# A change to a kernel

A Trainium2 kernel in raw Bass. Each change is traced through the code before it is run; then its result is given, and at the end why.

## The inputs

From the reference program:

~~~python
kernel_name = 'mk_perceiver_d2_seqx_r8_4fb63a'
~~~

The reference program's inputs, by name, type and shape:

~~~text
x: float32 [4, 128, 128]
ctx_1024: float32 [4, 2048, 128]
mask_BxS2_bk1: bool [4, 2048]
L0_xattn_Wq: float32 [128, 128]
L0_xattn_bq: float32 [128]
L0_xattn_Wk: float32 [128, 128]
L0_xattn_bk: float32 [128]
L0_xattn_Wv: float32 [128, 128]
L0_xattn_bv: float32 [128]
L0_xattn_Wo: float32 [128, 128]
L0_xattn_bo: float32 [128]
L0_attn_ln_w: float32 [128]
L0_attn_ln_b: float32 [128]
L0_attn_qkv_w: float32 [384, 128]
L0_attn_qkv_b: float32 [384]
L0_attn_out_w: float32 [128, 128]
L0_attn_out_b: float32 [128]
L0_ffn_wqkv: float32 [2, 128, 1536]
L0_ffn_q_scale: float32 [2, 64]
L0_ffn_k_scale: float32 [2, 64]
L0_ffn_wo: float32 [2, 512, 128]
L0_ffn_ln_g: float32 [2, 128]
L0_ffn_ln_b: float32 [2, 128]
L0_ffn_w1: float32 [2, 128, 682]
L0_ffn_b1: float32 [2, 682]
L0_ffn_w2: float32 [2, 341, 128]
L0_ffn_b2: float32 [2, 128]
L1_xattn_Wq: float32 [128, 128]
L1_xattn_bq: float32 [128]
L1_xattn_Wk: float32 [128, 128]
L1_xattn_bk: float32 [128]
L1_xattn_Wv: float32 [128, 128]
L1_xattn_bv: float32 [128]
L1_xattn_Wo: float32 [128, 128]
L1_xattn_bo: float32 [128]
L1_attn_W_spin: float32 [128, 128]
L1_attn_b_spin: float32 [128]
L1_attn_W_global: float32 [128, 128]
L1_attn_W_J: float32 [128, 128]
L1_attn_beta: float32 [1]
L1_ffn_gate_w: float32 [128, 8]
L1_ffn_sh_gate: float32 [128, 256]
L1_ffn_sh_up: float32 [128, 256]
L1_ffn_sh_down: float32 [256, 128]
L1_ffn_rt_gate: float32 [8, 128, 256]
L1_ffn_rt_up: float32 [8, 128, 256]
L1_ffn_rt_down: float32 [8, 256, 128]
~~~

## The kernel

This version passes the check below. Parts that the changes do not touch are left out, as marked.

~~~python
import concourse.bass as bass
from concourse import mybir
from contextlib import ExitStack
F32 = mybir.dt.float32
BF16 = mybir.dt.bfloat16
U8 = mybir.dt.uint8
ALU = mybir.AluOpType
ACT = mybir.ActivationFunctionType
AX = mybir.AxisListType
P = 128
B = 4
D = 128
H = 16
HD = D // H
CTX = 2048
TILES = CTX // P
PAIRS = H // 2
QUADS = H // 4
BANK = 512
# ... lines 20 to 32 stand in the diff
HID = 341
HT = (128, 128, 85)
E = 8
EI = 256
def spread(ap, axis, n):
    shape = list(ap.shape)
    assert shape[axis] == 1
    shape[axis] = n
    return ap.broadcast_to(shape)
def perceiver(nc, a, out):
    ctx = ExitStack()
    with ctx:
        def sb(name, shape, dt=F32):
            return ctx.enter_context(nc.sbuf_tensor(name, shape, dt))
        sems, loads = {}, {}
        def sem(name):
            if name not in sems:
                sems[name] = ctx.enter_context(nc.semaphore(name))
            return sems[name]
        NORMS = ("xattn0", "a0", "a1", "f0", "g0", "g1", "xattn1", "s1", "m1")
        APART = {"norm_ready": ("f0",), "normT_psum": ("a0", "f0"), "normT_ready": ("a0", "f0")}
        def nth(signal, tag):
            return [t for t in NORMS if t not in APART.get(signal, ())].index(tag) + 1
# ... lines 56 to 58 left out
        ctx_in = sb("ctx_in", [P, TILES, D])
        ctxT = sb("ctxT", [P, CTX])
        k_part = [sb(f"k_part{i}", [P, CTX], BF16) for i in range(3)]
        k_rest = sb("k_rest", [P, CTX])
        kstack = sb("kstack", [P, 2, PAIRS, CTX], BF16)
        vones = sb("vones", [P, TILES, H, VW])
        qstack = sb("qstack", [P, PAIRS, 2, B, P], BF16)
        q_part = [sb(f"q_part{i}", [P, B * P], BF16) for i in range(3)]
        row_init = sb("row_init", [P, BANK], BF16)
        probs = sb("probs", [P, 4, 4, P])
        sums = sb("sums", [P, P])
# ... lines 70 to 107 left out
        mask_u8 = sb("mask_u8", [P, B * CTX // P], U8)
        mask_bias = sb("mask_bias", [P, B * CTX // P], BF16)
# ... lines 110 to 119 left out
        xres = sb("xres", [P, B, D])
        ytmp = sb("ytmp", [P, B, D])
# ... lines 122 to 128 stand in the diff
                n *= s
            lo = scratch_at[0]
            scratch_at[0] += n
            assert scratch_at[0] <= PAIRS * CTX
# ... lines 133 to 140 stand in the diff
        k_dram = nc.dram_tensor("k_dram", (3, P, CTX), BF16, kind="Internal").ap()
        m_dram = nc.dram_tensor("m_dram", (B, CTX), BF16, kind="Internal").ap()
        q_dram = nc.dram_tensor("q_dram", (3, P, B * P), BF16, kind="Internal").ap()
# ... lines 144 to 146 left out
        a_qkv = carve(B, 3 * D)
        a_sq = carve(B, 2 * D)
        a_ss = sb("a_ss", [P, B, 2 * H])
# ... lines 150 to 170 stand in the diff
        f_act = f_qk[0].rearrange("p (a n) -> p a n", a=2), f_qk[1].rearrange("p (a n) -> p a n", a=2)
        f_act = [f_act[0][:, 0, :], f_act[0][:, 1, :], f_act[1][:, 0, :]]
# ... lines 173 to 176 left out
        f_qs = sb("f_qs", [P, B, FH])
        f_max = sb("f_max", [P, FH])
# ... lines 179 to 190 stand in the diff
        s_probs = carve(B, P)
        s_probsT = carve(B, P)
        s_meanrows = carve(B, P)
        m_xs = carve(B, D)
        m_xsT = carve(B, P)
        m_xe = [carve(B, P) for _ in range(2)]
        m_silu = [carve(B * P) for _ in range(3)]
        m_act = [carve(B, P) for _ in range(3)]
# ... lines 199 to 218 left out
        def pe_self_attention(pe, transposes):
# ... lines 220 to 230 left out
            def scores(u):
# ... lines 232 to 238 left out
                for c in range(2):
                    lo = 8 * half + 4 * c
# ... lines 241 to 243 left out
            def weigh(u):
                b, half = u // 2, u % 2
                pe.wait_ge(sem("a_exp_ready"), u + 1)
                if half == 0:
                    pe.wait_ge(sem("a_v_ready"), b + 2)
                    if b:
                        pe.wait_ge(sem("a_sums_ready"), b)
                for i in range(8):
                    h = 8 * half + i
                    last = pe.matmul(ps[32 * (h % 4):32 * (h % 4) + VW, OB, h // 4 * P:(h // 4 + 1) * P],
                                     a_v[:, b, h, :], a_probs[u % 2][:, i, :], start=True, stop=True)
                last.then_inc(sem("a_probs_used"), 1)
# ... lines 256 to 274 left out
        def pe_local_attention(pe, transposes, l):
# ... lines 276 to 286 left out
            def qk_rows(b):
# ... lines 288 to 291 left out
                for i in range(2):
                    for t in range(4):
                        lo = i * INNER + t * P
# ... lines 295 to 311 left out
            def weigh(b):
                pe.wait_ge(sem("f_probsTa_ready"), n + b + 1)
                pe.wait_ge(sem("f_probsTb_ready"), n + b + 1)
                if b:
                    pe.wait_ge(sem("f_oT_ready"), n + b)
                for h in range(FH):
                    last = pe.matmul(ps[FD * (h % 2):FD * (h % 2) + FD, OB, h // 2 * P:(h // 2 + 1) * P],
                                     f_v[b][:, h * FD:(h + 1) * FD], f_probsT[:, h, :], start=True, stop=True)
                last.then_inc(sem("f_o_psum"), 1)
# ... lines 321 to 342 left out
        def pe_gated(pe, transposes, l):
# ... lines 344 to 348 left out
            for m in range(3):
                for ag in range(2):
                    lo = ag * HID + m * P
# ... lines 352 to 367 left out
        def pe_middle1(pe, transposes):
# ... lines 369 to 404 left out
            def gate_and_up(k):
# ... lines 406 to 410 left out
                wg, wu, _ = unit_weights(k)
                src = flat(m_xe[e % 2][:, :, :] if e < E else xnT[:, :, :])
                pe.matmul(ps[:, 2 + 2 * (k % 3), :], wg, src, start=True, stop=True)
                pe.matmul(ps[:, 3 + 2 * (k % 3), :], wu, src, start=True, stop=True).then_inc(sem("m_gu_psum"), 1)
# ... lines 415 to 431 left out
        def act_middle0(act, copy):
# ... lines 433 to 438 left out
            for b in range(B):
                act.wait_ge(sem("a_qkv_ready"), b + 1)
# ... lines 441 to 446 stand in the diff
                act.wait_ge(sem("a_scores_psum"), u + 1)
# ... lines 448 to 450 left out
                act.activation(flat(a_probs[u % 2][:, :, :]), ps[:, bank:bank + 2, :].rearrange("p a c -> p (a c)"),
                               ACT.Exp, scale=HD ** 0.5).then_inc(sem("a_exp_ready"), 1)
                if u % 2:
# ... lines 454 to 457 left out
                    copy(a_sums[:, :, :], rows_from(OB)).then_inc(sem("a_sums_ready"), 1)
            act.wait_ge(sem("a_attnT_psum"), 1)
            copy(xnT[:, :, :], rows_from(XB)).then_inc(sem("a_attnT_ready"), 1)
            act.wait_ge(sem("w_f0"), loads["w_f0"])
            for l in range(2):
                n = l * B
                act.wait_ge(sem("f_yT_psum"), l + 1)
                copy(hT[0:64, :, :], rows_from(XB)[0:64])
                copy(hT[64:P, :, 1:P], rows_from(XB)[64:P, :, 0:P - 1]).then_inc(sem("f_hT_ready"), 1)
                for b in range(B):
# ... lines 468 to 473 left out
                    copy(f_v[b], ps[:, 4 + b % 2, :]).then_inc(sem("f_v_ready"), 1)
                act.wait_ge(sem("f_ss_ready"), n + B)
                act.activation(f_norm[:, :, :], f_ss[:, :, :], ACT.Sqrt).then_inc(sem("f_norm_ready"), 1)
                def q_rows(b):
# ... lines 478 to 480 left out
                    copy(f_qT[:, :, :], ps[:, 0, :].rearrange("p (t q) -> p t q", t=4)).then_inc(sem("f_qT_ready"), 1)
                q_rows(0)
                for b in range(B):
# ... lines 484 to 496 left out
                    copy(flat(f_probsT[:, 0:4, :]), ps[:, 4, :]).then_inc(sem("f_probsTa_ready"), 1)
# ... lines 498 to 500 left out
                    copy(f_oT[:, :, :], ps[:, OB, :].rearrange("p (t q) -> p t q", t=4)).then_inc(sem("f_oT_ready"), 1)
# ... lines 502 to 508 left out
        def act_middle1(act, copy):
# ... lines 510 to 512 left out
            copy(xnT[:, :, :], rows_from(XB)).then_inc(sem("normT_ready"), 1)
# ... lines 514 to 517 left out
            copy(s_eT[:, :, :], rows_from(2)).then_inc(sem("s_eT_ready"), 1)
# ... lines 519 to 524 left out
            copy(s_probsT[:, :, :], rows_from(XB)).then_inc(sem("s_probsT_ready"), 1)
# ... lines 526 to 528 left out
            copy(xnT[:, :, :], rows_from(XB)).then_inc(sem("normT_ready"), 1)
# ... lines 530 to 532 left out
            copy(m_xsT[:, :, :], rows_from(2)).then_inc(sem("m_xsT_ready"), 1)
# ... lines 534 to 540 left out
        def dve_middle0(dve, link, norm):
# ... lines 542 to 556 left out
            for b in range(B):
                dve.tensor_tensor(a_qk[:, b, :].rearrange("p (h d) -> p h d", d=HD),
                                  a_qkv[:, b, 0:2 * D].rearrange("p (h d) -> p h d", d=HD),
                                  wide(a_inv[:, b, :], HD), ALU.mult).then_inc(sem("a_qk_ready"), 1)
# ... lines 561 to 567 left out
            for b in range(B):
# ... lines 569 to 574 left out
                dve.tensor_tensor(attn_tok[:, b, :].rearrange("p (h d) -> p h d", d=HD), sumsT[:, :, 0:HD],
                                  wide(a_rden[:, :], HD), ALU.mult).then_inc(sem("a_attended"), 1)
# ... lines 577 to 583 left out
            for l in range(2):
                n = l * B
                for b in range(B):
# ... lines 587 to 591 left out
                    for i in range(2):
                        src = ps[:, 2 * (b % 2) + i, :].rearrange("p (h d) -> p h d", h=FH)
# ... lines 594 to 755 left out
        FREED_BY = {"T": "ctxT_ready", "K": "k_rest_ready", "V": "v_ready", "M": "max_taken"}
        @block.sync
        def _(sp):
            def load(dst, src, name):
                sp.dma_start(dst, src).then_inc(sem(name), 16)
# ... lines 761 to 763 left out
            def rows(ap):
                return spread(ap.rearrange("(a n) -> a n", a=1), 0, P)
            def load_context(b):
                src = a["ctx"][bass.ds(b, 1), :, :].rearrange("o (t p) d -> p (o t) d", p=P)
                for half in (slice(0, P // 2), slice(P // 2, P)):
                    sp.dma_start(ctx_in[half, :, :], src[half]).then_inc(sem("ctx_in_ready"), 16)
            def stack_queries(l):
                for i in range(3):
                    sp.wait_ge(sem(f"q_part{i}_ready"), l + 1)
                    if l and i == 0:
                        sp.wait_ge(sem("qstack_ready"), 192)
                    sp.dma_start(q_dram[i], q_part[i][:, :]).then_inc(sem("q_stored"), 16)
                sp.wait_ge(sem("q_stored"), 48 * (l + 1))
# ... lines 777 to 810 stand in the diff
                load(wout0[:, :], a["L0_attn_out_wT"], "w_a0")
# ... lines 812 to 824 left out
                for l in range(2):
# ... lines 826 to 833 left out
                    for ag in range(2):
                        for m in range(3):
                            lo = ag * HID + m * P
                            load(b1f[0:HT[m], l, ag, m:m + 1], col(a["L0_ffn_b1"][l, lo:lo + HT[m]]), "w_f0")
# ... lines 838 to 844 left out
                load(erank[:, :, :], spread(a["c_erank"].rearrange("(a b) e -> a b e", a=1), 0, P), "w_m1")
# ... lines 846 to 848 left out
            for l in range(2):
# ... lines 850 to 853 left out
                load(bx[l]["v"][:, :], rows(a[f"L{l}_xattn_bv"]), f"w_x{l}")
# ... lines 855 to 872 stand in the diff
                      .then_inc(sem("mask_stored"), 16)
                with sp.Fori(0, B - 1) as b:
                    sp.wait_ge(sem("ctxT_psum"), b * 2 + (2 * n0 + 2))
                    load_context(b + 1)
                    nxt_parity = sp.snap((b + 1) % 2)
                    if l:
                        sp.wait_ge(sem("k_part0_ready"), b * 2 + (2 * n0 + 4))
                        stack_mask(b + 1, nxt_parity)
                    stack_keys(b + (n0 + 1), nxt_parity)
# ... lines 882 to 888 stand in the diff
            load(sh_gate_up[:, 0, :], a["L1_ffn_sh_gate"], "w_e")
            load(sh_gate_up[:, 1, :], a["L1_ffn_sh_up"], "w_e")
            load(sh_down[:, :, :], a["L1_ffn_sh_down"].rearrange("(t k) n -> k t n", k=P), "w_e")
            sp.wait_ge(sem("out_ready"), 1)
            sp.dma_start(out.rearrange("b s d -> s b d"), xn2[:, :, :]).then_inc(sem("out_stored"), 16)
            sp.wait_ge(sem("out_stored"), 16)
        @block.tensor
        def _(pe):
            def transposes(src, bank, ready, count, name):
                pe.wait_ge(sem(ready), count)
                for b in range(B):
# ... lines 900 to 907 stand in the diff
                for u in range(2):
                    bank = free_pair(prev)
                    if u == 0:
                        pe.wait_ge(sem("ctx_in_ready"), n * 32 + 32)
                    for t in range(8):
# ... lines 913 to 919 stand in the diff
                    pe.wait_ge(sem("ctxT_ready"), n * 2 + (u + 1))
                    for c in range(2):
                        lo = (2 * u + c) * BANK
# ... lines 923 to 1000 stand in the diff
                for b in range(B):
                    last = pe.matmul(ps[:, OB, b * P:(b + 1) * P], xnT[:, b, :], wx[l]["o"][:, :], start=True, stop=True)
                last.then_inc(sem("xo_psum"), 1)
            def cross_attention(l):
                n0 = B * l
                transposes(xn, XB, "norm_ready", nth("norm_ready", f"xattn{l}"), "normT_psum")
# ... lines 1007 to 1045 stand in the diff
            pe.wait_ge(sem("w_x1"), loads["w_x1"])
            pe.wait_ge(sem("consts_ready"), 1)
# ... lines 1048 to 1052 left out
        def _(act):
            def copy(dst, src):
                return act.activation(dst, src, ACT.Copy)
            def context_rows(n, first=False):
                for u in range(2):
                    act.wait_ge(sem("ctxT_psum"), n * 2 + (u + 1))
                    if u == 0 and not first:
                        act.wait_ge(sem("v_psum"), n * 2)
                    copy(ctxT[:, u * 2 * BANK:(u + 1) * 2 * BANK],
                         ps[:, 2 * u:2 * u + 2, :].rearrange("p a c -> p (a c)")).then_inc(sem("ctxT_ready"), 1)
            def keys_high(l, n, first=False):
                for u in range(2):
                    act.wait_ge(sem("k_psum"), n * 2 + (u + 1))
                    if u == 0 and not first:
                        act.wait_ge(sem("k_stored"), n * 48)
                    act.activation(k_part[0][:, u * 2 * BANK:(u + 1) * 2 * BANK],
                                   ps[:, 2 * u:2 * u + 2, :].rearrange("p a c -> p (a c)"),
                                   ACT.Identity, bias=bx[l]["k"][:, :]).then_inc(sem("k_part0_ready"), 1)
            def keys_mid(n, c):
                act.wait_ge(sem("k_rest_ready"), n * 2 + (c // 2 + 1))
                cols = slice(c * BANK, (c + 1) * BANK)
                copy(k_part[1][:, cols], k_rest[:, cols]).then_inc(sem("k_part1_ready"), 1)
            def take_max_rows(n, b, j):
                act.wait_ge(sem("max_rows_psum"), n * 4 + (j + 1))
                for p in range(2):
                    last = copy(qstack[MASK_ROW:KROWS_EXP, 2 * j + p, :, b, :],
# ... lines 1079 to 1119 stand in the diff
            act.wait_ge(sem("w_x1"), loads["w_x1"])
            act.wait_ge(sem("psum_cleared"), 1)
            cross_attention(0)
            act_middle0(act, copy)
            cross_attention(1)
            act_middle1(act, copy)
        @block.vector
        def _(dve):
            chain = [0]
            def link(ins):
                chain[0] += 1
                ins.then_inc(sem("dve_chain"), 1)
                dve.wait_ge(sem("dve_chain"), chain[0])
            def norm(src, dst, tag, link=link):
                for b in range(B):
                    last = dve.bn_stats(stats[:, b, :], src[:, b, :])
# ... lines 1136 to 1146 left out
            def values(l, n):
                for u in range(2):
                    dve.wait_ge(sem("v_psum"), n * 2 + (u + 1))
                    for c in range(2):
                        bias = spread(bx[l]["v"][:, :].rearrange("p (a n) -> p a n", a=1), 1, 4)
                        last = dve.tensor_tensor(
                            vones[:, 8 * u + 4 * c:8 * u + 4 * c + 4, :, 0:HD],
                            ps[:, 2 * u + c, :].rearrange("p (t h d) -> p t h d", t=4, h=H),
                            bias.rearrange("p t (h d) -> p t h d", h=H), ALU.add)
                    last.then_inc(sem("v_ready"), 1)
            def keys_rest(l, n, first=False):
                for u in range(2):
                    dve.wait_ge(sem("k_part0_ready"), n * 2 + (u + 1))
                    if u == 0 and not first:
                        dve.wait_ge(sem("k_part2_ready"), n)
                    cols = slice(u * 2 * BANK, (u + 1) * 2 * BANK)
                    dve.scalar_tensor_tensor(k_rest[:, cols], ps[:, 2 * u:2 * u + 2, :].rearrange("p a c -> p (a c)"),
                                             bx[l]["k"][:, :], k_part[0][:, cols], ALU.add, ALU.subtract)\
                       .then_inc(sem("k_rest_ready"), 1)
            def take_max(n, j, m):
                dve.wait_ge(sem("max_psum"), n * 32 + (8 * j + m + 1))
                bank = 2 * (m % 2)
                dve.reduce_max(max_part[:, m // 2, m % 2:m % 2 + 1],
                               ps[:, bank:bank + 2, :].rearrange("p a c -> p (a c)"), axis=AX.X)\
                   .then_inc(sem("max_taken"), 1)
            def split_max(n, j, link, first=False):
                dve.wait_ge(sem("max_taken"), n * 32 + 8 * (j + 1))
                link(dve.tensor_reduce(neg_max[:, :], max_part[:, :, :], AX.X, ALU.max, negate=True))
                if not (first and j == 0):
                    dve.wait_ge(sem("max_rows_psum"), n * 4 + j)
                link(dve.tensor_copy(neg_split[:, :, 1], neg_max[:, :]))
                link(dve.tensor_tensor(neg_rest[:, :], neg_max[:, :], neg_split[:, :, 1], ALU.subtract))
                link(dve.tensor_copy(neg_split[:, :, 2], neg_rest[:, :]))
                dve.tensor_tensor(neg_split[:, :, 3], neg_rest[:, :], neg_split[:, :, 2], ALU.subtract)\
                   .then_inc(sem("neg_split_ready"), 1)
            def attend(n, b, j, link):
                dve.wait_ge(sem("sumsT_psum"), n * 4 + (j + 1))
                sumsT = ps[:, XB, 0:P].rearrange("p (i w) -> p i w", i=4)
                link(dve.reciprocal(rden[:, :], sumsT[:, :, HD]))
# ... lines 1186 to 1203 stand in the diff
                dve.wait_ge(sem("q_psum"), l + 1)
                link(dve.tensor_scalar(q_rest[0], ps[:, OB, :], bx[l]["q"][:, :], None, ALU.add))
# ... lines 1206 to 1210 left out
                dve.tensor_copy(q_part[1][:, :], q_rest[1]).then_inc(sem("q_part1_ready"), 1)
# ... lines 1212 to 1235 stand in the diff
                dve.tensor_tensor(x[:, :, :], x[:, :, :], ytmp[:, :, :], ALU.add).then_inc(sem(f"x_attended{l}"), 1)
                dve.wait_ge(sem(f"x_attended{l}"), 1)
            dve.memset(ps[:, OB, :], 0.0).then_inc(sem("psum_cleared"), 1)
            link(dve.memset(qstack[:, :, :, :, :].rearrange("p j e b q -> p (j e b q)").bitcast(mybir.dt.uint32), 0))
            ones_bf = qstack[MASK_ROW:MASK_ROW + 1, :, :, :, :].rearrange("p j e b q -> p (j e b q)")
            dve.memset(ones_bf.bitcast(mybir.dt.uint32), 0x3F803F80).then_inc(sem("qstack_cleared"), 1)
            dve.memset(neg_split[:, :, 0], 1.0)
            dve.memset(vones[:, :, :, HD], 1.0)
# ... lines 1244 to 1258 left out
        def _(pool):
# ... lines 1260 to 1266 left out
            def split_keys(n, first=False):
                if not first:
                    pool.wait_ge(sem("k_stored"), n * 48)
                pool.wait_ge(sem("k_part1_ready"), n * 4 + 4)
                alone(pool.tensor_tensor(k_part[2][:, :], k_rest[:, :], k_part[1][:, :], ALU.subtract),
# ... lines 1272 to 1280 stand in the diff
            cross_attention(0)
# ... lines 1282 to 1295 left out
    both = lambda u, v: np.concatenate([u, v], axis=1)
# ... lines 1297 to 1313 left out
    for name, value in inputs.items():
# ... lines 1315 to 1331 left out
~~~

## The check

Each version is built for the chip and then run in the instruction-level simulator with its race detector on. The run must end, and the outputs must be finite and agree with the reference within bounds. A version can fail by a data race, a semaphore race, a deadlock, NaN or inf, wrong values, a read of memory that it has not written, or a refusal by the build. The simulator fills memory that was never written with NaN and refuses most reads of bytes that still belong to an earlier tile. The race detector takes semaphore waits and drains, with what follows from them, as order. Queue order serves between TensorE's matmuls and transposes, except in the row-tile case below; on another engine it does not order a compute instruction's write after an earlier compute instruction's read, whatever the distance. It also counts as data races, when nothing orders them, two engines on one PSUM bank and 32-partition quadrant, reads included; two matmuls from different row tiles of one tiling mode into one bank and quadrant; and two Pool instructions in which different Q7 cores both read or both write the same 16 partitions, the cores being counted from each operand's start partition. A wait on an engine's compute instruction covers its earlier compute instructions. Most reads of SBUF or PSUM bytes last written under another tensor's name are refused, padding included.

## Change 1, to the kernel above

~~~diff
--- before.py
+++ after.py
@@ -20,13 +20,17 @@
 CHUNKS = CTX // BANK
 VW = HD + 1
 STACK = 6 * HD
-PART_K = (0, 0, 1, 1, 2, 0)
-PART_Q = (0, 1, 0, 1, 0, 2)
+PART_K = (0, 0, 0, 1, 1, 2)
+PART_Q = (0, 1, 2, 0, 1, 0)
 MASK_ROW = 2 * STACK
 KROWS_MAX = MASK_ROW + 1
 KROWS_EXP = MASK_ROW + 4
 MASKED = -1.0e25
-MAX_PLAN = (2, 1, 2, 1, 2, 1, 2, 1, 2, 1, 1, 0, 0, 0, 0, 0)
+SLOTS = QUADS * TILES
+AHEAD = 24
+MAX_PLAN = [0, 0, 0] + [2 if t in (4, 8, 12) else 1 for t in range(3, SLOTS)]
+KEYS_MID_AT = (2, 4, 5, 7)
+MAX_ROWS_AT = 12
 FH = 8
 FD = 64
 INNER = FH * FD
@@ -122,7 +126,8 @@
         y = sb("y", [P, B, D])
         q_rest = [t[:, :, :].rearrange("p b d -> p (b d)") for t in (ytmp, xres)]
         scratch = kstack[:, :, :, :].rearrange("p a b c -> p (a b c)").bitcast(F32)
-        scratch_at = [0]
+        HALF = PAIRS * CTX // 2
+        scratch_at = [HALF]
         def carve(*shape):
             n = 1
             for s in shape:
@@ -133,8 +138,6 @@
             v = scratch[:, lo:lo + n]
             if len(shape) == 2:
                 v = v.rearrange("p (a b) -> p a b", a=shape[0])
-            if len(shape) == 3:
-                v = v.rearrange("p (a b c) -> p a b c", a=shape[0], b=shape[1])
             return v
         ps = ctx.enter_context(nc.psum_tensor("ps", [P, 8, BANK], F32))
         E0, OB, XB = 4, 6, 7
@@ -150,21 +153,20 @@
         a_norm = sb("a_norm", [P, B, 2 * H])
         a_inv = sb("a_inv", [P, B, 2 * H])
         a_qk = carve(B, 2 * D)
-        a_v = carve(B, H, VW)
         a_kT = carve(B, P)
         a_qblk = [carve(H, P) for _ in range(2)]
-        a_probs = [carve(8, P) for _ in range(2)]
-        a_sums = carve(4, P)
+        idle = probs[:, :, :, :].rearrange("p a b c -> p (a b c)")
+        a_probs = [idle[:, i * 8 * P:(i + 1) * 8 * P].rearrange("p (a b) -> p a b", a=8) for i in range(2)]
+        a_v = k_rest[:, 0:B * H * VW].rearrange("p (b h w) -> p b h w", b=B, h=H)
+        a_sums = k_rest[:, B * H * VW:B * H * VW + 4 * P].rearrange("p (a b) -> p a b", a=4)
         a_rden = sb("a_rden", [P, H])
-        scratch_at[0] = 0
-        f_sq = [carve(2 * INNER) for _ in range(2)]
+        scratch_at[0] = HALF
+        f_sq = [idle[:, i * 2 * INNER:(i + 1) * 2 * INNER] for i in range(2)]
         f_cos = [carve(2 * INNER) for _ in range(2)]
         f_sin = [carve(2 * INNER) for _ in range(2)]
         f_qk = [carve(2 * INNER) for _ in range(B)]
-        f_v = [carve(INNER) for _ in range(B)]
-        f_qT = carve(4, P)
-        f_kT = carve(4, P)
-        f_oT = carve(4, P)
+        f_v = [k_rest[:, i * INNER:(i + 1) * INNER] for i in range(B)]
+        f_qT, f_kT, f_oT = [ctx_in[:, 4 * i:4 * i + 4, :] for i in range(3)]
         f_probs = f_sq[0].rearrange("p (h k) -> p h k", h=FH)
         f_probsT = f_cos[0].rearrange("p (h k) -> p h k", h=FH)
         f_gelu = [f_sin[0][:, 0:512], f_sin[0][:, 512:1024], f_sin[1][:, 0:512]]
@@ -179,12 +181,11 @@
         f_bias = sb("f_bias", [P, FH])
         f_den = sb("f_den", [P, FH])
         f_rden = sb("f_rden", [P, FH])
-        scratch_at[0] = 0
         gate_up = scratch[:, 0:4096].rearrange("p (a e n) -> p a e n", a=2, e=E)
         down = scratch[:, 4096:6144].rearrange("p (e t n) -> p e t n", e=E, t=2)
         sh_gate_up = scratch[:, 6144:6656].rearrange("p (a n) -> p a n", a=2)
         sh_down = scratch[:, 6656:6912].rearrange("p (a n) -> p a n", a=2)
-        scratch_at[0] = 6912
+        scratch_at[0] = HALF
         s_T = carve(B, P)
         s_tok = carve(B, D)
         s_eT = carve(B, P)
@@ -441,6 +442,7 @@
                 act.activation(a_sq[:, b, :], a_qkv[:, b, 0:2 * D], ACT.Square).then_inc(sem("a_sq_ready"), 1)
             act.wait_ge(sem("a_ss_ready"), B)
             act.activation(a_norm[:, :, :], a_ss[:, :, :], ACT.Sqrt).then_inc(sem("a_norm_ready"), 1)
+            act.wait_ge(sem("k_part2_ready"), B + 1)
             act.wait_ge(sem("a_qkT_psum"), 1)
             copy(a_kT[:, :, :], rows_from(5)).then_inc(sem("a_kT_ready"), 1)
             for u in range(2 * B):
@@ -777,34 +779,33 @@
                 sp.wait_ge(sem("qstack_cleared"), 1)
                 for par in range(2):
                     for r in range(6):
-                        lo = par * STACK + r * HD
+                        lo = (2 * r + par) * HD
                         src = q_dram[PART_Q[r]].rearrange("(j e d) n -> e d j n", e=2, d=HD)[par]
                         sp.dma_start(qstack[lo:lo + HD, :, par, :, :].rearrange("d j b q -> d j (b q)"), src)\
                           .then_inc(sem("qstack_ready"), 16)
             def stack_keys(n, parity, first=False):
                 if not first:
-                    sp.wait_ge(sem("kstack_ready"), n * 192)
-                sp.wait_ge(sem("k_part0_ready"), n * 2 + 2)
-                sp.dma_start(k_dram[0], k_part[0][:, :]).then_inc(sem("k_stored"), 16)
-                for i in (1, 2):
-                    sp.wait_ge(sem(f"k_part{i}_ready"), n * 4 + 4 if i == 1 else n + 1)
+                    sp.wait_ge(sem("kstack_ready"), n * 96)
+                for i in range(3):
+                    per = (2, 4, 1)[i]
+                    sp.wait_ge(sem(f"k_part{i}_ready"), n * per + per)
                     sp.dma_start(k_dram[i], k_part[i][:, :]).then_inc(sem("k_stored"), 16)
-                sp.wait_ge(sem("k_stored"), n * 48 + 48)
-                for par in range(2):
+                    sp.wait_ge(sem("k_stored"), n * 48 + 16 * (i + 1))
                     for r in range(6):
-                        lo = par * STACK + r * HD
-                        src = k_dram[PART_K[r]].rearrange("(j e d) n -> e d j n", e=2, d=HD)[par]
-                        dst = kstack[lo:lo + HD, bass.ds(parity, 1), :, :].rearrange("d o j n -> d (o j) n")
-                        sp.dma_start(dst, src).then_inc(sem("kstack_ready"), 16)
+                        if PART_K[r] == i:
+                            lo = 2 * HD * r
+                            dst = kstack[lo:lo + 2 * HD, bass.ds(parity, 1), :, :].rearrange("p o j n -> p (o j) n")
+                            sp.dma_start(dst, k_dram[i].rearrange("(j p) n -> p j n", p=2 * HD))\
+                              .then_inc(sem("kstack_ready"), 16)
             def stack_mask(b, parity):
                 src = spread(m_dram[bass.ds(b, 1), :].rearrange("o (a n) -> o a n", a=1), 1, PAIRS)
                 dst = kstack[MASK_ROW:MASK_ROW + 1, bass.ds(parity, 1), :, :].rearrange("d o j n -> d (o j) n")
                 sp.dma_start(dst, src).then_inc(sem("mask_stacked"), 16)
-            def rows_under(times):
-                src = spread(row_init[MASK_ROW:KROWS_EXP, :].rearrange("d (a n) -> d a n", a=1), 1, 2 * PAIRS * CTX // BANK)
-                dst = kstack[MASK_ROW:KROWS_EXP, :, :, :].rearrange("d o j (c n) -> d (o j c) n", n=BANK)
-                sp.dma_start(dst, src)\
-                  .then_inc(sem("rows_stacked"), 16)
+            def rows_under(parities):
+                times = len(parities) * PAIRS * CTX // BANK
+                src = spread(row_init[MASK_ROW:KROWS_EXP, :].rearrange("d (a n) -> d a n", a=1), 1, times)
+                dst = kstack[MASK_ROW:KROWS_EXP, parities[0]:, :, :].rearrange("d o j (c n) -> d (o j c) n", n=BANK)
+                sp.dma_start(dst, src).then_inc(sem("rows_stacked"), 16)
             def weights_after():
                 load(wqkv0[:, :], a["L0_attn_qkv_wT"], "w_a0")
                 load(bqkv0[:, :], rows(a["L0_attn_qkv_b"]), "w_a0")
@@ -855,18 +856,17 @@
                 load(bx[l]["o"][:, :], rows(a[f"L{l}_xattn_bo"]), f"w_x{l}")
             load(mask_u8[:, :], a["mask"].rearrange("(p f) -> p f", p=P), "mask_loaded")
             sp.wait_ge(sem("row_init_ready"), 2)
-            rows_under(0)
+            rows_under((0, 1))
             for l in range(2):
                 n0 = B * l
                 if l:
                     sp.wait_ge(sem("q_part2_ready"), 2)
-                    rows_under(1)
-                    sp.wait_ge(sem("mask_stored"), 16)
+                    rows_under((1,))
+                stack_queries(l)
+                if l:
                     sp.wait_ge(sem("rows_stacked"), 32)
-                    stack_mask(0, 0)
-                stack_queries(l)
-                stack_keys(n0, 0, first=(l == 0))
                 if l == 0:
+                    stack_keys(n0, 0, first=True)
                     weights_after()
                     sp.wait_ge(sem("mask_bias_ready"), 1)
                     sp.dma_start(m_dram.rearrange("b (p f) -> (b p) f", p=P // B), mask_bias[:, :])\
@@ -882,7 +882,11 @@
                 if l == 0:
                     sp.wait_ge(sem("ctxT_psum"), 2 * B)
                     load_context(0)
-            sp.wait_ge(sem("x_attended1"), 1)
+                    sp.wait_ge(sem("k_part0_ready"), 2 * B + 2)
+                    sp.wait_ge(sem("mask_stored"), 16)
+                    stack_mask(0, 0)
+                    stack_keys(B, 0)
+            sp.wait_ge(sem("v_psum"), 4 * B)
             load(gate_up[:, 0, :, :], a["L1_ffn_rt_gate"].rearrange("e k n -> k e n"), "w_e")
             load(gate_up[:, 1, :, :], a["L1_ffn_rt_up"].rearrange("e k n -> k e n"), "w_e")
             load(down[:, :, :, :], a["L1_ffn_rt_down"].rearrange("e (t k) n -> k e t n", k=P), "w_e")
@@ -900,8 +904,7 @@
                     last = pe.transpose(ps[:, bank, b * P:(b + 1) * P], src[:, b, :], ident[:, :])
                 last.then_inc(sem(name), 1)
             def free_pair(prev):
-                kind, value = prev[-2]
-                if kind is not None:
+                for kind, value in prev[-2]:
                     pe.wait_ge(sem(FREED_BY[kind]), value)
                 return 2 * (len(prev) % 2)
             def transpose_context(n, prev):
@@ -913,7 +916,7 @@
                         last = pe.transpose(ps[:, bank + t // 4, (t % 4) * P:(t % 4 + 1) * P],
                                             ctx_in[:, 8 * u + t, :], ident[:, :])
                     last.then_inc(sem("ctxT_psum"), 1)
-                    prev.append(("T", n * 2 + (u + 1)))
+                    prev.append([("T", n * 2 + (u + 1))])
             def project_keys(l, n, prev):
                 for u in range(2):
                     bank = free_pair(prev)
@@ -923,78 +926,89 @@
                         last = pe.matmul(ps[:, bank + c, :], wx[l]["k"][:, :], ctxT[:, lo:lo + BANK],
                                          start=True, stop=True)
                     last.then_inc(sem("k_psum"), 1)
-                    prev.append(("K", n * 2 + (u + 1)))
-            def project_values(l, n, prev):
-                for u in range(2):
+                    prev.append([("K", n * 2 + (u + 1))])
+            def project_values(l, n, prev, halves=(0, 1)):
+                for u in halves:
                     bank = free_pair(prev)
                     for t in range(8):
                         tile = 8 * u + t
                         last = pe.matmul(ps[:, bank + t // 4, (t % 4) * P:(t % 4 + 1) * P],
                                          ctxT[:, tile * P:(tile + 1) * P], wx[l]["v"][:, :], start=True, stop=True)
                     last.then_inc(sem("v_psum"), 1)
-                    prev.append(("V", n * 2 + (u + 1)))
+                    prev.append([("V", n * 2 + (u + 1))])
             def max_chunk(n, b, parity, j, c, prev):
                 i, k = c // 4, c % 4
                 if c % 2 == 0:
                     free_pair(prev)
                 bank = 2 * (len(prev) % 2) + c % 2
                 if j == 0 and c == 0:
-                    pe.wait_ge(sem("kstack_ready"), n * 192 + 192)
+                    pe.wait_ge(sem("kstack_ready"), n * 96 + 96)
                 pair, half = 2 * j + i // 2, i % 2
                 last = pe.matmul(ps[:, bank, :], qstack[0:KROWS_MAX, pair, half, b, :],
                                  kstack[0:KROWS_MAX, parity, pair, k * BANK:(k + 1) * BANK], start=True, stop=True)
                 if c % 2:
                     last.then_inc(sem("max_psum"), 1)
-                    prev.append(("M", n * 32 + (8 * j + c // 2 + 1)))
+                    prev.append([("M", n * 32 + (8 * j + c // 2 + 1))])
             def max_rows(n, j):
                 pe.wait_ge(sem("neg_split_ready"), n * 4 + (j + 1))
                 for i in range(4):
                     last = pe.matmul(ps[MASK_ROW:KROWS_EXP, XB, i * P:(i + 1) * P], neg_split[:, i, :], ident_bf[:, :],
                                      start=True, stop=True)
                 last.then_inc(sem("max_rows_psum"), 1)
-            def weigh(n, j, t):
-                pe.wait_ge(sem("exp_ready"), n * 64 + (16 * j + t + 1))
-                slot = (16 * j + t) % 4
-                if t == 0:
+            def weigh(n, s):
+                j, t = s // TILES, s % TILES
+                pe.wait_ge(sem("exp_ready"), n * 64 + (s + 1))
+                if t == 0 and j >= 1:
                     pe.wait_ge(sem("sums_ready"), n * 4 + j)
                 for i in range(4):
                     last = pe.matmul(ps[32 * i:32 * i + VW, OB, 0:P], vones[:, t, 4 * j + i, :],
-                                     probs[:, slot, i, :], start=(t == 0), stop=(t == TILES - 1))
+                                     probs[:, s % 4, i, :], start=(t == 0), stop=(t == TILES - 1))
                 last.then_inc(sem("probs_used"), 1)
             def transpose_sums(n, j):
                 pe.wait_ge(sem("sums_ready"), n * 4 + (j + 1))
                 pe.transpose(ps[:, XB, 0:P], sums[:, :], ident[:, :]).then_inc(sem("sumsT_psum"), 1)
-            def quad(l, n, b, parity, j, nxt, prev):
-                pe.wait_ge(sem("max_rows_ready"), n * 4 + (j + 1))
-                c = 0
-                for t in range(TILES):
-                    if t >= 2:
-                        pe.wait_ge(sem("exp_ready"), n * 64 + (16 * j + t - 1))
+            def second_pass(l, n, b, parity, nxt, prev):
+                g = AHEAD
+                for s in range(SLOTS):
+                    j, t = s // TILES, s % TILES
+                    if t == 0:
+                        pe.wait_ge(sem("max_rows_ready"), n * 4 + (j + 1))
+                    if s >= 2:
+                        pe.wait_ge(sem("exp_ready"), n * 64 + (s - 1))
                     for p in range(2):
                         pair = 2 * j + p
-                        last = pe.matmul(ps[:, E0 + t % 2, p * 2 * P:(p + 1) * 2 * P],
+                        last = pe.matmul(ps[:, E0 + s % 2, p * 2 * P:(p + 1) * 2 * P],
                                          kstack[0:KROWS_EXP, parity, pair, t * P:(t + 1) * P],
                                          qstack[0:KROWS_EXP, pair, :, b, :], start=True, stop=True)
                     last.then_inc(sem("scores_psum"), 1)
-                    if nxt is not None:
-                        for _ in range(MAX_PLAN[t]):
-                            max_chunk(*nxt, c, prev)
-                            c += 1
-                    if t == 1:
-                        if j == 0:
-                            pe.wait_ge(sem("v_ready"), n * 2 + 2)
-                    if t >= 1:
-                        weigh(n, j, t - 1)
+                    for _ in range(MAX_PLAN[s]):
+                        if g < SLOTS:
+                            max_chunk(n, b, parity, g // 16, g % 16, prev)
+                        elif nxt is not None and g < SLOTS + AHEAD:
+                            if l and g == SLOTS:
+                                pe.wait_ge(sem("mask_stacked"), b * 16 + 32)
+                            max_chunk(*nxt, g // 16 - QUADS, g % 16, prev)
+                        g += 1
+                    if s == 1:
+                        pe.wait_ge(sem("v_ready"), n * 2 + 2)
+                    if s >= 1:
+                        weigh(n, s - 1)
                     if t == 3 and j >= 1:
                         transpose_sums(n, j - 1)
-                pe.wait_ge(sem("attended"), n * 4 + j)
+                    if t == MAX_ROWS_AT:
+                        if j < QUADS - 1:
+                            max_rows(n, j + 1)
+                        elif nxt is not None:
+                            max_rows(nxt[0], 0)
+            def end_pass(l, n, nxt, prev):
                 if nxt is not None:
-                    max_rows(nxt[0], nxt[3])
-                weigh(n, j, TILES - 1)
-                if j == QUADS - 1:
-                    if nxt is not None:
-                        pe.wait_ge(sem("max_rows_ready"), nxt[0] * 4 + 1)
-                    transpose_sums(n, j)
+                    project_values(l, nxt[0], prev, (0,))
+                weigh(n, SLOTS - 1)
+                if nxt is not None:
+                    project_values(l, nxt[0], prev, (1,))
+                else:
+                    pe.wait_ge(sem("attended"), n * 4 + (QUADS - 1))
+                transpose_sums(n, QUADS - 1)
             def project_out(l):
                 transposes(attn_tok, XB, "attended", 16 * (l + 1), "attnT_psum")
                 pe.wait_ge(sem("attnT_ready"), l + 1)
@@ -1007,39 +1021,39 @@
                 pe.wait_ge(sem("normT_ready"), nth("normT_ready", f"xattn{l}"))
                 pe.matmul(ps[:, OB, :], wx[l]["q"][:, :], xnT[:, :, :].rearrange("p b q -> p (b q)"),
                           start=True, stop=True).then_inc(sem("q_psum"), 1)
-                prev = [(None, None), (None, None)]
-                transpose_context(n0, prev)
-                project_keys(l, n0, prev)
+                prev = [[], []]
+                if l == 0:
+                    transpose_context(n0, prev)
+                    project_keys(l, n0, prev)
+                project_values(l, n0, prev)
                 pe.wait_ge(sem("qstack_ready"), 192 * (l + 1))
                 pe.wait_ge(sem("rows_stacked"), 16 * (l + 1))
                 if l:
                     pe.wait_ge(sem("mask_stacked"), 16)
-                for c in range(16):
-                    max_chunk(n0, 0, 0, 0, c, prev)
-                max_rows(n0, 0)
-                def last_maxima(n):
-                    return [("M", n * 32 + 7), ("M", n * 32 + 8)]
+                for g in range(AHEAD):
+                    max_chunk(n0, 0, 0, g // 16, g % 16, prev)
+                    if g == 19:
+                        max_rows(n0, 0)
+                def before(n):
+                    return [[("V", n * 2 + 1), ("M", n * 32 + (AHEAD // 2 - 1))],
+                            [("V", n * 2 + 2), ("M", n * 32 + AHEAD // 2)]]
                 with pe.Fori(0, B - 1) as b:
                     n = b + n0
                     parity, nxt_parity, nb = pe.snap(b % 2), pe.snap((b + 1) % 2), pe.snap(b + 1)
-                    prev = last_maxima(n)
-                    project_values(l, n, prev)
+                    prev = before(n)
                     transpose_context(n + 1, prev)
                     project_keys(l, n + 1, prev)
-                    for j in range(QUADS):
-                        if j < QUADS - 1:
-                            nxt = (n, b, parity, j + 1)
-                        else:
-                            if l:
-                                pe.wait_ge(sem("mask_stacked"), b * 16 + 32)
-                            nxt = (n + 1, nb, nxt_parity, 0)
-                        quad(l, n, b, parity, j, nxt, prev)
+                    nxt = (n + 1, nb, nxt_parity)
+                    second_pass(l, n, b, parity, nxt, prev)
+                    end_pass(l, n, nxt, prev)
                     assert len(prev) % 2 == 0
                 n, b, parity = n0 + B - 1, B - 1, (B - 1) % 2
-                prev = last_maxima(n)
-                project_values(l, n, prev)
-                for j in range(QUADS):
-                    quad(l, n, b, parity, j, (n, b, parity, j + 1) if j < QUADS - 1 else None, prev)
+                prev = before(n)
+                if l == 0:
+                    transpose_context(n + 1, prev)
+                    project_keys(1, n + 1, prev)
+                second_pass(l, n, b, parity, None, prev)
+                end_pass(l, n, None, prev)
                 project_out(l)
             pe.wait_ge(sem("w_base"), loads["w_base"])
             pe.wait_ge(sem("w_x0"), loads["w_x0"])
@@ -1079,41 +1093,50 @@
                                 ps[MASK_ROW:KROWS_EXP, XB, p * 2 * P:(p + 1) * 2 * P]
                                 .rearrange("r (h q) -> r h q", h=2))
                 last.then_inc(sem("max_rows_ready"), 1)
-            def quad(l, n, b, j, nxt, nxt_batch=None):
-                for t in range(TILES):
-                    act.wait_ge(sem("scores_psum"), n * 64 + (16 * j + t + 1))
-                    if t >= 4:
-                        act.wait_ge(sem("probs_used"), n * 64 + (16 * j + t - 3))
-                    act.activation(probs[:, (16 * j + t) % 4, :, :], ps[:, E0 + t % 2, :]
+            def take_sums(n, j):
+                act.wait_ge(sem("probs_used"), n * 64 + 16 * (j + 1))
+                copy(sums[:, :], ps[:, OB, 0:P]).then_inc(sem("sums_ready"), 1)
+            def second_pass(n, b, nxt, nxt_keys):
+                for s in range(SLOTS):
+                    j, t = s // TILES, s % TILES
+                    act.wait_ge(sem("scores_psum"), n * 64 + (s + 1))
+                    if s >= 4:
+                        act.wait_ge(sem("probs_used"), n * 64 + (s - 3))
+                    act.activation(probs[:, s % 4, :, :], ps[:, E0 + s % 2, :]
                                    .rearrange("p (i q) -> p i q", i=4), ACT.Exp, scale=HD ** -0.5)\
                        .then_inc(sem("exp_ready"), 1)
-                    if j == 0 and nxt_batch is not None and t in (3, 5, 7, 9):
-                        keys_mid(nxt_batch, (t - 3) // 2)
-                if nxt is not None:
-                    take_max_rows(*nxt)
-                act.wait_ge(sem("probs_used"), n * 64 + 16 * (j + 1))
-                act.wait_ge(sem("sumsT_psum"), n * 4 + j)
-                copy(sums[:, :], ps[:, OB, 0:P]).then_inc(sem("sums_ready"), 1)
+                    if t == 0 and j >= 1:
+                        take_sums(n, j - 1)
+                    if t == MAX_ROWS_AT:
+                        if j < QUADS - 1:
+                            take_max_rows(n, b, j + 1)
+                        elif nxt is not None:
+                            take_max_rows(*nxt, 0)
+                    if nxt_keys is not None and s in KEYS_MID_AT:
+                        keys_mid(nxt_keys, KEYS_MID_AT.index(s))
+                take_sums(n, QUADS - 1)
             def norm_rows(tag):
                 act.wait_ge(sem("normT_psum"), nth("normT_psum", tag))
                 copy(xnT[:, :, :], ps[:, XB, :].rearrange("p (b q) -> p b q", b=B)).then_inc(sem("normT_ready"), 1)
             def cross_attention(l):
                 n0 = B * l
                 norm_rows(f"xattn{l}")
-                context_rows(n0, first=(l == 0))
-                keys_high(l, n0, first=(l == 0))
-                for c in range(CHUNKS):
-                    keys_mid(n0, c)
+                if l == 0:
+                    context_rows(n0, first=True)
+                    keys_high(l, n0, first=True)
+                    for c in range(CHUNKS):
+                        keys_mid(n0, c)
                 take_max_rows(n0, 0, 0)
                 with act.Fori(0, B - 1) as b:
                     n, nb = b + n0, act.snap(b + 1)
                     context_rows(n + 1)
                     keys_high(l, n + 1)
-                    for j in range(QUADS):
-                        quad(l, n, b, j, (n, b, j + 1) if j < QUADS - 1 else (n + 1, nb, 0), n + 1)
+                    second_pass(n, b, (n + 1, nb), n + 1)
                 n, b = n0 + B - 1, B - 1
-                for j in range(QUADS):
-                    quad(l, n, b, j, (n, b, j + 1) if j < QUADS - 1 else None)
+                if l == 0:
+                    context_rows(n + 1)
+                    keys_high(1, n + 1)
+                second_pass(n, b, None, n + 1 if l == 0 else None)
                 act.wait_ge(sem("attnT_psum"), l + 1)
                 copy(xnT[:, :, :], ps[:, XB, :].rearrange("p (b q) -> p b q", b=B)).then_inc(sem("attnT_ready"), 1)
             act.wait_ge(sem("w_x0"), loads["w_x0"])
@@ -1186,18 +1209,17 @@
                 dst = attn_tok[:, b, 4 * HD * j:4 * HD * (j + 1)].rearrange("p (i d) -> p i d", i=4)
                 weight = spread(rden[:, :].rearrange("p (i a) -> p i a", a=1), 2, HD)
                 dve.tensor_tensor(dst, sumsT[:, :, 0:HD], weight, ALU.mult).then_inc(sem("attended"), 1)
-            LINKS = {True: QUADS * 4 + QUADS, False: (QUADS - 1) * 4 + QUADS}
-            def batch(l, n, b, n_next, link):
-                for j in range(QUADS):
-                    nxt = (n, j + 1) if j < QUADS - 1 else (n_next, 0) if n_next is not None else None
-                    for m in range(8):
-                        if nxt is not None:
-                            take_max(*nxt, m)
-                        if m == 3 and j >= 1:
-                            attend(n, b, j - 1, link)
-                    if nxt is not None:
-                        split_max(*nxt, link)
-                attend(n, b, QUADS - 1, link)
+            LINKS = 4 * QUADS + QUADS
+            def second_pass(n, b, n_next, link):
+                for m in range(AHEAD // 2, (AHEAD + SLOTS) // 2):
+                    j = m // 8
+                    if m >= AHEAD // 2 + 8 and m % 8 == 6:
+                        attend(n, b, j - 2, link)
+                    at = (n, j) if j < QUADS else (n_next, j - QUADS) if n_next is not None else None
+                    if at is not None:
+                        take_max(*at, m % 8)
+                        if m % 8 == 7:
+                            split_max(*at, link)
             def cross_attention(l):
                 n0 = B * l
                 norm(x, xn, f"xattn{l}").then_inc(sem("norm_ready"), 1)
@@ -1212,24 +1234,30 @@
                 dve.wait_ge(sem("q_part1_ready"), l + 1)
                 dve.tensor_tensor(q_part[2][:, :], q_rest[1], q_part[1][:, :], ALU.subtract)\
                    .then_inc(sem("q_part2_ready"), 1)
-                keys_rest(l, n0, first=(l == 0))
-                for m in range(8):
-                    take_max(n0, 0, m)
-                split_max(n0, 0, link, first=(l == 0))
+                if l == 0:
+                    keys_rest(l, n0, first=True)
+                values(l, n0)
+                for m in range(AHEAD // 2):
+                    take_max(n0, m // 8, m % 8)
+                    if m == 7:
+                        split_max(n0, 0, link, first=(l == 0))
                 start = chain[0]
                 with dve.Fori(0, B - 1) as b:
                     within = [0]
                     def link_b(ins):
                         within[0] += 1
                         ins.then_inc(sem("dve_chain"), 1)
-                        dve.wait_ge(sem("dve_chain"), b * LINKS[True] + (start + within[0]))
-                    values(l, b + n0)
+                        dve.wait_ge(sem("dve_chain"), b * LINKS + (start + within[0]))
                     keys_rest(l, b + (n0 + 1))
-                    batch(l, b + n0, b, b + (n0 + 1), link_b)
-                    assert within[0] == LINKS[True], within
-                chain[0] += (B - 1) * LINKS[True]
-                values(l, n0 + B - 1)
-                batch(l, n0 + B - 1, B - 1, None, link)
+                    second_pass(b + n0, b, b + (n0 + 1), link_b)
+                    values(l, b + (n0 + 1))
+                    attend(b + n0, b, QUADS - 1, link_b)
+                    assert within[0] == LINKS, within
+                chain[0] += (B - 1) * LINKS
+                if l == 0:
+                    keys_rest(1, n0 + B)
+                second_pass(n0 + B - 1, B - 1, None, link)
+                attend(n0 + B - 1, B - 1, QUADS - 1, link)
                 dve.wait_ge(sem("xo_psum"), l + 1)
                 bias = spread(bx[l]["o"][:, :].rearrange("p (a n) -> p a n", a=1), 1, B)
                 link(dve.tensor_tensor(ytmp[:, :, :], ps[:, OB, :].rearrange("p (b d) -> p b d", b=B), bias, ALU.add))
@@ -1272,9 +1300,12 @@
                       "k_part2_ready", n + 1)
             def cross_attention(l):
                 rstd_of(f"xattn{l}")
-                split_keys(B * l, first=(l == 0))
+                if l == 0:
+                    split_keys(0, first=True)
                 with pool.Fori(0, B - 1) as b:
                     split_keys(b + (B * l + 1))
+                if l == 0:
+                    split_keys(B)
             alone(pool.memset(row_init[MASK_ROW:KROWS_EXP, :], 1.0), "row_init_ready", 1)
             alone(pool.memset(row_init[MASK_ROW:MASK_ROW + 1, :], 0.0), "row_init_ready", 2)
             alone(pool.memset(half_neg[:, :], -0.5), "half_ready", 1)
~~~

### Trace

1. Hunks in order.
- Constants: product order `PART_K`/`PART_Q`, `SLOTS`=64, `AHEAD`=24, `MAX_PLAN` over 64 slots.
- Scratch starts at `HALF`, the parity 1 half of `kstack`. `a_probs` and `f_sq` move to `probs`; `a_v`, `a_sums`, `f_v` to `k_rest`; `f_qT`, `f_kT`, `f_oT` to `ctx_in`.
- ACT gains a `k_part2_ready` wait.
- SP: interleaved rows, six stacking DMAs per batch, `rows_under(parities)`, layer 1's first keys stacked at the end of layer 0, expert loads after `v_psum` 16.
- PE, ACT, DVE, Pool: one 64-slot pass per batch, 24 maxima chunks ahead, values before the pass.

2. Row layout. A key block takes 16 rows at `2 * HD * r`, split `(j p)`, so row 16r+8e+d holds head 2j+e. The query side writes `(2 * r + par) * HD`, the same rows, and the other parity's rows stay zero from the memset. The pairs (0,0),(0,1),(0,2),(1,0),(1,1),(2,0) are the old six products. Six DMAs give 96 per batch, matching `n * 96 + 96`. Each store is waited at `n * 48 + 16 * (i + 1)` before its reads, and k_dram is rewritten only after `kstack_ready` n*96.

3. Carved space, in floats of 8192.
- a: 1536+1024+1024+512+4096 = 8192.
- f: 2048+2048+4096 = 8192.
- s/m: eight of 512, two of 512, six of 512 = 8192.
- These fit exactly; no printed line carves more, and the left-out lines cannot be added.
- Aliases: `probs` 2048 = 2×1024; `k_rest` 576+512 = 1088, and 4×512 = 2048 for `f_v`; `ctx_in` uses tiles 0–11 of 16.

4. Chunk count. `MAX_PLAN` is three zeros, 61 ones and three extras: 64 = 40 left of this batch + 24 of the next. After slot s (s≥12) s+1 chunks are issued. DVE runs m=12..43, 32 pairs. Pair indices: T 2, K 2, M 32, V 2 plus the starting 2 is 40, even. `before(n)` names V 2n+1 with M 32n+11 for banks 0–1 and V 2n+2 with M 32n+12 for banks 2–3. This is right both for the first batch (V then M) and later ones (M then V). `LINKS`: splits at m=15,23,31,39 give 16, four attends give 4; total 20.

5. Deadlock between PE chunks and DVE? `attend(0)` stands before m=22. Its transpose is at s=19; chunks through s=19 number 20, ending m=21, so DVE can reach it. `attend(1)` before m=30 needs s=35, where 36 chunks end m=29. `attend(2)` before m=38 needs s=51, where 52 end m=37. Splits: j=1 after s=8 against `max_rows` at s=12; j=2 after s=23 against 28; j=3 after 39 against 44; the next batch's after 55 against 60. The initial `max_rows` at g=19 needs only m=0..7, while pairs 8 and 9 need m=6,7 taken. No cycle.

6. XB loses its old `attended` wait. Can `max_rows` write it while DVE reads sumsT? `max_rows(J)` waits for `split_max(J)` at m=8J+7; `attend(J-2)` at 8J+6 is earlier on DVE and is covered. Can ACT's `take_max_rows(J)` meet `attend(J-1)`? The latter's transpose follows PE's `max_rows_ready` wait at t=0 of quad J. The last transpose waits for `sums_ready` 4n+4, after ACT's read of the next rows. The next pass's `max_rows(1)` follows `attend(3)` through its split. The Trainium skill's PSUM page says that even two reads on one bank and quadrant collide, so these links matter; all hold.

7. `copy(sums...)` lost its `sumsT_psum` wait. It waits for `probs_used` 64n+16(j+1), a PE matmul issued after `transpose_sums(j-1)`; for j=0 the old transpose lies in the previous end_pass. Ordered. OB: `weigh` at t=0, j≥1 waits for `sums_ready`; for j=0 the prior `transpose_sums(3)` already waited for it.

8. `rden` in the last batch: no split follows `attend(2)`. Would the reciprocal overwrite what the multiply still reads? PE waits `attended` 4n+3 before the last transpose, and `attend(3)` waits for that transpose. Elsewhere a split's chain waits lie between the attends.

9. `vones`. Values of n+1 are written while the pass ends. `v_psum` for tiles 0–7 comes after `weigh(62)`, and `weigh(63)` reads tile 15 only; tiles 8–15 are projected after it. `ctxT` of n+1 waits `v_psum` 2(n+1), i.e. values n done. `k_rest`'s next write waits `k_part2_ready`, which also orders `k_part[1]`'s rewrite through `k_rest_ready`.

10. Layer boundary.
- `stack_keys(4)` writes parity 0 after `k_part0_ready` 10. ACT emits that after batch 2's exps, hence its scores; batch 3 and scratch are parity 1.
- `stack_mask(0,0)` sits behind the same wait and `mask_stored`. Row 96–98's partners in parity 0 keep their ones; `rows_under((1,))` restores parity 1, and the wait for `rows_stacked` 32 precedes later masks.
- Context 4 is loaded after `ctxT_psum` 8. In layer 1, b=0 waits only for 10, already met; but SP first waits for layer 1's `q_part`s, after the local attention's use of `ctx_in`.
- Layer 1's weights: PE, ACT and DVE each wait `w_x1` before the first attention.

11. Correction to a count in step 10: parity 0 rows 97–99 keep the ones; row 96 takes the mask.

12. Middle 0's new buffers. `a_probs` writes come after ACT waited for all `probs_used`. `a_sums` is written by ACT after `k_part2_ready` 5, so after Pool's `split_keys(4)`. That wait can be met: `k_part1_ready` 20 comes from ACT's own slots 2,4,5,7 and `k_stored` 192 from batch 3. The writer of `a_v` and its ones is left out. A DVE write ahead of any tie to Pool would race with Pool's read of `k_rest`; the printed lines show none.

13. Expert loads: `v_psum` 16 is values of n=7, u=1, issued after every score, maximum and weigh of batch 6. They fill parity 0 up to 6912 < 8192, while batch 7 reads parity 1 and the middle scratch starts at 8192.

14. Operands stay legal: the stacking destination steps partitions in dim 0 alone, as the SBUF page demands, and `max_rows` still lands at partition 96.

15. Weighing: no fault found on the printed lines. The riskiest access is the reuse of `k_rest` for `a_v`/`a_sums` while layer 1's first keys are being split. `act.wait_ge(sem("k_part2_ready"), B + 1)` closes it for ACT, with the unseen `a_v` writer as the remaining doubt. The forecast is a pass.

Verdict before the run: it passes the check (chance of passing: 77 in 100).

### Result

The version passed the check.

## Why change 1 passed

A near version failed with a data race:

~~~text
PsumBankConflict: PSUM bank conflict (core 0): PE WRITE(ps) and the earlier Activation READ(ps) both use PSUM bank 6, partitions 0-31, and nothing orders them: the earlier instruction is Activation instruction #39 and engine PE is only synchronized with Activation instructions through #38.
Prior Instruction I-6799 : ACT Activation wait:S[probs_used]>=R[Activation_tmp_6788] out=[dt.float32@sums_set:[[128, 128], [1, 128]]] in=[dt.float32@ps_set+3072:[[4096, 128], [1, 128]], 0, 1, 0] func=ActivationFunctionType.Copy  update:S[sums_ready]++1
[cut]
~~~

From that version to this one:

~~~diff
--- before.py
+++ after.py
@@ -959,6 +959,8 @@
                 j, t = s // TILES, s % TILES
                 pe.wait_ge(sem("exp_ready"), n * 64 + (s + 1))
+                if t == 0 and j >= 1:
+                    pe.wait_ge(sem("sums_ready"), n * 4 + j)
                 for i in range(4):
-                    last = pe.matmul(ps[32 * i:32 * i + VW, OB, j % 2 * P:(j % 2 + 1) * P], vones[:, t, 4 * j + i, :],
+                    last = pe.matmul(ps[32 * i:32 * i + VW, OB, 0:P], vones[:, t, 4 * j + i, :],
                                      probs[:, s % 4, i, :], start=(t == 0), stop=(t == TILES - 1))
                 last.then_inc(sem("probs_used"), 1)
@@ -1005,4 +1007,6 @@
                 if nxt is not None:
                     project_values(l, nxt[0], prev, (1,))
+                else:
+                    pe.wait_ge(sem("attended"), n * 4 + (QUADS - 1))
                 transpose_sums(n, QUADS - 1)
             def project_out(l):
@@ -1092,5 +1096,5 @@
             def take_sums(n, j):
                 act.wait_ge(sem("probs_used"), n * 64 + 16 * (j + 1))
-                copy(sums[:, :], ps[:, OB, j % 2 * P:(j % 2 + 1) * P]).then_inc(sem("sums_ready"), 1)
+                copy(sums[:, :], ps[:, OB, 0:P]).then_inc(sem("sums_ready"), 1)
             def second_pass(n, b, nxt, nxt_keys):
                 for s in range(SLOTS):
~~~

The place most easily broken is bank `OB` (6) at a quad change. The change moves the copy of quad j-1's sums into the next quad: at `t == 0` ACT issues the exp of slot 16j, then `take_sums(n, j - 1)`. PE's `weigh(16j)` waits for `exp_ready` n*64 + 16j + 1, which that exp already meets, so `exp_ready` says nothing about the copy behind it. What orders the copy is `if t == 0 and j >= 1:` with `pe.wait_ge(sem("sums_ready"), n * 4 + j)`. For j = 0 the previous batch's `transpose_sums(n, QUADS - 1)` has already waited for its fourth copy.

The near version lacked that wait and alternated column halves, `j % 2 * P:(j % 2 + 1) * P`. The message fits: PE is synchronized through Activation #38, and #39, the copy at `ps_set+3072` (6 × 512, columns 0 to 127), is unordered with PE's write to bank 6, partitions 0-31. Likely this is `weigh(16)` against `take_sums(n, 0)`; the message names no PE instruction.

The deciding rule is the PSUM page's, and the message applies it: two engines on one bank and quadrant collide even at disjoint columns. Separate halves therefore could not replace the wait. By that page the near version would be exposed on a chip; not run there.

The trace in hindsight. The forecast was right. Step 7 decided it: "weigh at t=0, j≥1 waits for sums_ready", with j = 0 closed by the earlier transpose. Step 15 ranked the `k_rest` reuse as riskiest instead; the near run shows that the `OB` handover races without its wait, and no run shown tests the `k_rest` reuse without its wait.

One statement was false: step 10's "Row 96–98's partners in parity 0 keep their ones". `MASK_ROW` is 96 and `KROWS_EXP` is 100, so rows 97 to 99 keep ones and row 96 takes the mask; step 11 says so.

Step 12 rested on the left-out writer of `a_v`, and step 3's totals on left-out lines that might carve more. The pass settles both: no race in the simulator, and no failed space assertion in the build. It does not settle the chip.

To carry over. When a PSUM read on one engine is moved behind the instruction whose semaphore the next writer waits for, check that the waits of the writer's engine also cover that read; other columns of the same bank and quadrant do not separate them.
